# A change to a kernel

A Trainium2 kernel in raw Bass. Each change is traced through the code before it is run; then its result is given, and at the end why.

## The inputs

From the reference program:

~~~python
kernel_name = 'mk_macaron_d2_jaxref_r8_4ea749'
~~~

The reference program's inputs, by name, type and shape:

~~~text
L0_attn_x: float32 [8, 256, 128]
L0_attn_time_decay: float32 [128]
L0_attn_time_first: float32 [128]
L0_attn_W_tm: float32 [128, 384]
L0_attn_g1: float32 [128]
L0_attn_b1: float32 [128]
L0_attn_tmk: float32 [1, 1, 128]
L0_attn_tmv: float32 [1, 1, 128]
L0_attn_tmr: float32 [1, 1, 128]
L0_attn_W_cm: float32 [128, 512]
L0_attn_W_cp: float32 [512, 128]
L0_attn_g2: float32 [128]
L0_attn_b2: float32 [128]
L0_attn_cmk: float32 [1, 1, 128]
L0_attn_cmr: float32 [1, 1, 128]
L0_ffn_w_router: float32 [128, 8]
L0_ffn_fc1_w: float32 [8, 128, 256]
L0_ffn_fc2_w: float32 [8, 128, 128]
L0_ffn_gate_w: float32 [128, 256]
L0_ffn_up_w: float32 [128, 256]
L0_ffn_down_w: float32 [256, 128]
L1_attn_W_in: float32 [256, 128]
L1_attn_W_dt: float32 [16, 128]
L1_attn_b_dt: float32 [16]
L1_attn_W_B: float32 [1024, 128]
L1_attn_W_C: float32 [1024, 128]
L1_attn_W_out: float32 [128, 128]
L1_attn_A_log: float32 [16]
L1_ffn_w12: float32 [8, 256, 128]
L1_ffn_w3: float32 [8, 128, 128]
L1_ffn_shared_w1: float32 [512, 128]
L1_ffn_shared_w2: float32 [512, 128]
L1_ffn_shared_w3: float32 [128, 512]
L1_ffn_router_w: float32 [8, 128]
L1_ffn_expert_bias: float32 [8]
~~~

## The kernel

This version passes the check below. Parts that the changes do not touch are left out, as marked.

~~~python
from contextlib import ExitStack
import concourse.bass as bass
from concourse import mybir
ALU = mybir.AluOpType
ACT = mybir.ActivationFunctionType
AX = mybir.AxisListType
F32 = mybir.dt.float32
F32R = mybir.dt.float32r
BF16 = mybir.dt.bfloat16
U32 = mybir.dt.uint32
P = 128
BATCH, SEQ = 8, 256
TOKENS = BATCH * SEQ
TILES = TOKENS // P
BT = 4
BLK = BT * P
NBLK = TILES // BT
EXPERTS = 8
# ... lines 19 to 22 left out
        self.sem = sem
        self.base = 0
    def at(self, value):
        least = value if isinstance(value, int) else value.min_val
        assert least + self.base > 0
        return value + self.base
# ... lines 29 to 35 left out
class RawWeights:
    def __init__(self, sb, c, tag, jobs, extra=(), one_semaphore=True, raws=None):
        self.jobs, self.extra = jobs, extra
        self.raws = raws or [sb(f"{tag}_rawbuf{k}", [P] + list(j[0]), F32)[:] for k, j in enumerate(jobs)]
# ... lines 40 to 44 left out
    def load(self, sp, some=slice(None)):
        for (shape, parts, hi, lo), raw, (count, total) in list(zip(self.jobs, self.raws, self.arrived))[some]:
# ... lines 47 to 53 left out
def split_hi(nc, act, c, job):
    (shape, parts, hi, lo), raw, (count, total) = job
    act.wait_ge(count.sem, count.at(total))
    nc.scalar.copy(hi, raw).then_inc(c["raw_hi"].sem, 1)
# ... lines 58 to 61 left out
def three_pass(pe, out, weights, moving, start, stop):
    pe.matmul(out, weights[0], moving[0], start=start, stop=False)
    pe.matmul(out, weights[0], moving[1], start=False, stop=False)
    return pe.matmul(out, weights[1], moving[0], start=False, stop=stop)
class FfnKind:
    def __init__(self, weights, softmax, bias=None):
        self.w, self.softmax, self.bias = weights, softmax, bias
        self.units, self.shared = weights.units, weights.shared
def ffn_stream(nc, tag, counts, spare, sb, ps, x, xt, consts, kinds, gate_dram, norm, loads=(), splits=(), out_dram=None, entry=None, begun=False, heads=False, opening=None):
    splits = split_jobs(splits)
    OWN = len(opening[0].jobs) if opening else 0
    LEAD, BEHIND = 4, 2
    ROWS = 4
    RING = 5
    BLOCKS = NBLK * len(kinds)
# ... lines 77 to 88 stand in the diff
    c = counts
    credit = {"down": RING, "sil": 2, "p1": 2, "hhi": RING, "hlo": RING, "prod": 4, "acc_s": 1, "ot": 1, "out": 1, "gts": 1,
              "store": 1, "xt": 1, "lgs": 1}
    for name, k in credit.items():
# ... lines 93 to 95 left out
    def unit(n, u):
        S, U = kind(n).shared, kind(n).units
        if n < BLOCKS - 1:
# ... lines 99 to 108 left out
    def soft(n):
        return n < BLOCKS and kind(n).softmax
    def step(n, k):
# ... lines 112 to 114 left out
        return (n + 1, k - U) if n + 1 < BLOCKS else None
    def cols(n):
        return bass.ts(n % NBLK, BLK)
    def tile_of(n, j):
        return n % NBLK * BT + j
    with ExitStack() as ctx:
        def tile(name, shape, dt=F32):
            return ctx.enter_context(sb(f"{tag}_{name}", shape, dt))
        stats, moments, veps, rstd, xn = (norm[n] for n in ("stats", "moments", "veps", "rstd", "xn"))
        logits_t = tile("logits_t", [EXPERTS, BLK])
        key = tile("key", [P, BT, EXPERTS])
        th = tile("th", [P, BT, EXPERTS])
# ... lines 127 to 136 left out
        gate_row = tile("gate_row", [P, ROWS, BLK])
        sil = tile("sil", [P, 2, BLK])
        p1 = tile("p1", [P, 2, BLK])
        prod = tile("prod", [P, RING, BLK])
        hhi = tile("hhi", [P, RING, BLK], F32R)
        hlo = tile("hlo", [P, RING, BLK], F32R)
        acc_s = tile("acc_s", [P, BLK])
        ps_a = ctx.enter_context(ps(f"{tag}_ps_a", [P, 2, BLK], F32))
        ps_b = ctx.enter_context(ps(f"{tag}_ps_b", [P, 2, BLK], F32))
        ps_acc = ctx.enter_context(ps(f"{tag}_ps_acc", [P, BLK], F32))
        ps_t = ctx.enter_context(ps(f"{tag}_ps_t", [P, BLK], F32))
        ps_l = ctx.enter_context(ps(f"{tag}_ps_l", [P, BLK], F32))
        ps_o = ctx.enter_context(ps(f"{tag}_ps_o", [P, BLK], F32))
        block = ctx.enter_context(nc.Block())
        gates_w = gates[:].rearrange("p e j -> p j e")
        rank = consts["iota8"]
        def few(t):
            return t.unsqueeze(2).broadcast_to([P, BT, EXPERTS])
        def turned_logits():
            return ps_t[:, 0:BT * EXPERTS].rearrange("p (j e) -> p j e", j=BT)
        @block.tensor
        def _(pe):
# ... lines 159 to 181 left out
            def turn_x(n):
                pe.wait_ge(c["xn"].sem, c["xn"].at(n + 1))
                pe.wait_ge(c["gts"].sem, c["gts"].at(min(n, BLOCKS)))
                if n > BLOCKS:
                    pe.wait_ge(c["xlo"].sem, c["xlo"].at(n))
                for j in range(BT):
                    last = pe.transpose(ps_t[:, bass.ts(j, P)], xn[:, j], consts["ident"][:])
                last.then_inc(c["xt"].sem, 1)
            def route(n):
                xs = [xhi[:, cols(n)], xlo[:, cols(n)]]
                pe.wait_ge(c["xlo"].sem, c["xlo"].at(n + 1))
                pe.wait_ge(c["lgs"].sem, c["lgs"].at(n))
                three_pass(pe, ps_l[0:EXPERTS, :], [t[:] for t in kind(n).w.router], xs, True, True).then_inc(c["lg"].sem, 1)
            def turn_logits(n):
                pe.wait_ge(c["lgs"].sem, c["lgs"].at(n + 1))
                for j in range(BT):
                    last = pe.transpose(ps_t[:, bass.ts(j, EXPERTS)], logits_t[:, bass.ts(j, P)],
                                        consts["ident"][0:EXPERTS, 0:EXPERTS])
                last.then_inc(c["lgt"].sem, 1)
            def turn_gates(n):
# ... lines 202 to 207 stand in the diff
                for j in range(BT):
                    last = pe.transpose(ps_o[:, bass.ts(j, P)], acc_s[:, bass.ts(j, P)], consts["ident"][:])
                last.then_inc(c["ot"].sem, 1)
            def body(n):
                U = kind(n).units
                for p in range(U):
# ... lines 214 to 219 left out
                    if n + 1 < BLOCKS:
# ... lines 221 to 223 left out
                            turn_gates(n + 1)
                    if n + 2 < HEADED and p == (6 if soft(n + 1) else 7):
                        turn_x(n + 2)
                    if n + 2 < BLOCKS and p == U - 1:
# ... lines 228 to 233 stand in the diff
                pe.wait_ge(c["filled"].sem, c["filled"].at(4))
            if not begun:
                turn_x(0)
            split_up_to(2)
# ... lines 238 to 241 left out
            up(0, 2)
            turn_gates(0)
            turn_x(1)
            up(0, 3)
# ... lines 246 to 251 stand in the diff
            def gate(n, u):
                g = at_unit(n, u)
                act.wait_ge(c["a"].sem, c["a"].at(g + 1))
                act.wait_ge(c["p1"].sem, c["p1"].at(g - 1))
                nc.scalar.activation(sil[:, u % 2], ps_a[:, u % 2], ACT.Silu).then_inc(c["sil"].sem, 1)
            def high(n, u):
# ... lines 258 to 263 left out
                nc.scalar.copy(hhi[:, u % R], prod[:, u % R]).then_inc(c["hhi"].sem, 1)
            def high_x(n):
                act.wait_ge(c["xt"].sem, c["xt"].at(n + 1))
                nc.scalar.copy(xhi[:, cols(n)], ps_t[:]).then_inc(c["xhi"].sem, 1)
            def take_logits(n):
                act.wait_ge(c["lg"].sem, c["lg"].at(n + 1))
                nc.scalar.copy(logits_t[:], ps_l[0:EXPERTS, :]).then_inc(c["lgs"].sem, 1)
            def tanh(n):
                if kind(n).softmax:
                    act.wait_ge(c["gap"].sem, c["gap"].at(n + 1))
                    nc.scalar.activation(gth[:], gap[:], ACT.Tanh, scale=0.5).then_inc(c["gth"].sem, 1)
                else:
                    act.wait_ge(c["lgt"].sem, c["lgt"].at(n + 1))
                    nc.scalar.activation(th[:], turned_logits(), ACT.Tanh, scale=0.5).then_inc(c["gth"].sem, 1)
            def take_gates(n):
                act.wait_ge(c["gt"].sem, c["gt"].at(n + 1))
                act.wait_ge(c["store"].sem, c["store"].at(n))
                nc.scalar.copy(gates_t[:], ps_t[0:EXPERTS * BT, 0:P]).then_inc(c["gts"].sem, 1)
            def take_out(n):
                act.wait_ge(c["down"].sem, c["down"].at(at_unit(n, kind(n).units)))
                act.wait_ge(c["ot"].sem, c["ot"].at(n))
                nc.scalar.copy(acc_s[:], ps_acc[:]).then_inc(c["acc_s"].sem, 1)
            def body(n):
                U = kind(n).units
                for p in range(U):
# ... lines 289 to 293 left out
                    if n + 1 < BLOCKS:
# ... lines 295 to 301 left out
                        high_x(n + 2)
                    if heads and (n, p) == (BLOCKS - 1, 10):
                        high_x(BLOCKS + 2)
                    for k in SPLITS.get((n, p), ()) if splits else ():
# ... lines 306 to 311 stand in the diff
                last = apply_norm(nc, x, entry, m, which)
                if which:
                    last.then_inc(c["r_tok"].sem, 1)
            def own(k):
# ... lines 316 to 334 left out
            for n in range(BLOCKS):
                body(n)
        @block.vector
        def _(dve):
# ... lines 339 to 355 left out
            def measure(n):
                if n >= NBLK:
                    dve.wait_ge(c["out"].sem, c["out"].at(n - NBLK + 1))
                for j in range(BT):
                    last = nc.vector.bn_stats(stats[:, j], x[:, tile_of(n, j)])
                last.then_inc(c["stats"].sem, 1)
                dve.wait_ge(c["stats"].sem, c["stats"].at(n + 1))
                for j in range(BT):
                    last = nc.vector.bn_aggr(moments[:, j], stats[:, j])
                last.then_inc(c["moments"].sem, 1)
# ... lines 366 to 403 left out
            def add_out(n):
                dve.wait_ge(c["ot"].sem, c["ot"].at(n + 1))
                xb = x[:, bass.ts(n % NBLK, BT)]
                nc.vector.scalar_tensor_tensor(out=xb, in0=ps_o[:].rearrange("p (j c) -> p j c", j=BT), scalar=0.5,
                                               in1=xb, op0=ALU.mult, op1=ALU.add).then_inc(c["out"].sem, 1)
            def body(n):
                U = kind(n).units
                for p in range(U):
# ... lines 412 to 418 left out
                    if n + 1 < BLOCKS and p == (1 if kind(n + 1).softmax else 2):
# ... lines 420 to 425 left out
                    if n + 3 < HEADED and p == U - 2:
                        measure(n + 3)
                    if heads and n == BLOCKS - 1:
                        if p == 5:
                            measure(BLOCKS + 2)
                        if p == 8:
                            normal(BLOCKS + 2)
                        if p == 10:
                            low_x(BLOCKS + 2)
                    if entry:
                        next_stage(n, p)
                    for k in DVE_SPLITS.get((n, p), ()) if splits else ():
                        split_lo(nc, dve, c, splits[k], k)
            def next_stats(m):
                take_stats(nc, x, entry, m).then_inc(c["r_st"].sem, 1)
                dve.wait_ge(c["r_st"].sem, c["r_st"].at(m + 1))
                take_moments(nc, entry, m).then_inc(c["r_mom"].sem, 1)
# ... lines 443 to 449 stand in the diff
                if opening:
                    split_lo(nc, dve, c, splits[k], k)
            def landed(k):
# ... lines 453 to 456 left out
            if not begun:
                landed(0)
                measure(0)
# ... lines 460 to 463 left out
                if not opening:
                    measure(1)
                low_x(0)
                if opening:
                    landed(1)
                    measure(1)
            own(3)
            normal(1)
            if not opening:
                measure(2)
# ... lines 474 to 476 left out
            if opening:
                landed(2)
                measure(2)
# ... lines 480 to 485 left out
            for n in range(BLOCKS):
                body(n)
            add_out(BLOCKS - 1)
        @block.gpsimd
        def _(pool):
# ... lines 491 to 498 left out
            def scale(n):
# ... lines 500 to 502 left out
                G.tensor_tensor(rstd[:], veps[:], consts["minus_half"][:, 0:BT], ALU.pow).then_inc(c["rstd"].sem, 1)
            def weights(n):
# ... lines 505 to 542 left out
            if opening:
                G.memset(consts["ident"][:], 0.0).then_inc(c["filled"].sem, 1)
                G.memset(consts["minus_half"][:], -0.5).then_inc(c["filled"].sem, 1)
# ... lines 546 to 563 left out
        def _(sp):
            def rows(n, between=None):
                part = n % NBLK
                sp.wait_ge(c["gts"].sem, c["gts"].at(n + 1))
                sp.dma_start(gate_dram[bass.ts(part, EXPERTS * BT)], gates_t[:]).then_inc(c["stored"].sem, 16)
                sp.wait_ge(c["stored"].sem, c["stored"].at(n * 16 + 16))
                sp.sem_inc(c["store"].sem, 1)
                for e in range(EXPERTS):
# ... lines 572 to 577 left out
                    sp.dma_start(gate_row[:, e % ROWS], source.broadcast_to([P, BLK])).then_inc(c[f"row{e % ROWS}"].sem, 16)
# ... lines 579 to 605 left out
    for n in range(BLOCKS):
# ... lines 607 to 625 left out
def take_stats(nc, x, entry, m):
    for j in range(m * BT, m * BT + BT):
        last = nc.vector.bn_stats(entry["stats"][:, j], x[:, j])
    return last
def take_moments(nc, entry, m):
    for j in range(m * BT, m * BT + BT):
        last = nc.vector.bn_aggr(entry["mom"][:, j], entry["stats"][:, j])
    return last
def scale_norms(nc, pool, c, consts, entry, m):
    G = nc.gpsimd
    some = slice(BT * m, BT * (m + 1))
    r, mean, var = entry["rs"][:, m], entry["mom"][:, some, 0], entry["mom"][:, some, 1]
# ... lines 638 to 642 left out
    G.tensor_tensor(r[:, 2:4].rearrange("p a b -> p (a b)"), r[:, 0:2].rearrange("p a b -> p (a b)"),
                    consts["minus_half"][:, 0:2 * BT], ALU.pow).then_inc(c["r_c1"].sem, 1)
    pool.wait_ge(c["r_c1"].sem, c["r_c1"].at(2 * m + 2))
    G.tensor_tensor(r[:, 5:7], r[:, 2:4], r[:, 4:5].broadcast_to([P, 2, BT]), ALU.mult).then_inc(c["r_rs"].sem, 1)
def apply_norm(nc, x, entry, m, which):
    dst, scale, bias = (("ytok", 2, 5), ("ztok", 3, 6))[which]
    for j in range(BT):
        r = entry["rs"][:, m]
# ... lines 651 to 656 stand in the diff
    for dst, src in (("omk", "tmk"), ("omv", "tmv"), ("omr", "tmr"), ("omck", "cmk"), ("omcr", "cmr")):
        last = V.tensor_scalar(v[dst], v[src], -1.0, 1.0, ALU.mult, ALU.add)
    last.then_inc(c["r_om"].sem, 1)
    V.tensor_tensor(v["nuwh"], v["u"], v["w"], ALU.add).then_inc(c["r_uw"].sem, 1)
    dve.wait_ge(c["r_uw"].sem, c["r_uw"].at(1))
    V.tensor_scalar(v["nuwh"], v["nuwh"], -0.5, None, ALU.mult).then_inc(c["r_vec"].sem, 1)
def prepare_mixing(nc, dve, c, v, consts, entry, w):
    V = nc.vector
    dve.wait_ge(c["r_om"].sem, c["r_om"].at(1))
    for q, om in enumerate(("omk", "omv", "omr")):
        V.tensor_scalar(entry["diag"][:, q], consts["ident"][:], v[om], None, ALU.mult)
    V.tensor_scalar(entry["half_ident"][:], consts["ident"][:], 0.5, None, ALU.mult)
    V.tensor_tensor(w["tm"][:], w["tm"][:], w["tmrow"][:], ALU.mult).then_inc(c["r_prep"].sem, 1)
def rwkv_phase(nc, counts, spare, sb, ps, x, xt, consts, w, v, entry, norm):
    LOW = -1e38
    NS = BLK // SEQ
    T1 = SEQ + 1
    GROWN = 4
    c = counts
    with ExitStack() as ctx:
        def one(name, shape, dt=F32):
            return ctx.enter_context(sb(f"rw_{name}", shape, dt))
        def tiles(name, shape, dt=F32):
            return [one(f"{name}{h}", shape, dt) for h in range(2)]
# ... lines 681 to 693 stand in the diff
            return t.rearrange("p (b t) -> p b t", b=NS)
        def mid(buf):
            return buf[:, :, 1:T1]
        def prev(buf):
            return buf[:, :, 0:SEQ]
        def key_bank(m):
            return mixed[2 * (m % 2)]
        def val_bank(m):
            return mixed[2 * (m % 2) + 1]
        def gate_of(m):
            return ztok[m][:].rearrange("p j c -> p (j c)")
        def kk_bank(n):
            return grown[1 - n % 2]
        @block.tensor
        def _(pe):
            def turn_in(m):
                h = m % 2
                pe.wait_ge(c["r_tok"].sem, c["r_tok"].at(m + 1))
                if m >= 2:
                    pe.wait_ge(c["r_tok2"].sem, c["r_tok2"].at(m - 1))
                    pe.wait_ge(c["r_zf2"].sem, c["r_zf2"].at(m - 1))
                for src, bank in ((ytok, key_bank(m)), (ztok, val_bank(m))):
                    for j in range(BT):
                        last = pe.transpose(bank[:, bass.ts(j, P)], src[m][:, j], ident[:])
# ... lines 718 to 728 stand in the diff
            def mix_val(m):
                mix(m, 1, val_bank(m)).then_inc(c["r_v"].sem, 1)
            def mix_rec(m):
                if m:
                    pe.wait_ge(c["r_tr"].sem, c["r_tr"].at(m))
                mix(m, 2, mixed[4]).then_inc(c["r_r"].sem, 1)
            def turn_x2(m):
# ... lines 736 to 738 left out
                for j in range(BT):
                    b, s = j // 2, j % 2
                    last = pe.transpose(key_bank(m)[:, bass.ts(j, P)], x2[h][:, b, 1 + s * P:1 + (s + 1) * P], ident[:])
                last.then_inc(c["r_t2"].sem, 1)
            def turn_z2(m):
# ... lines 744 to 746 left out
                for j in range(BT):
                    last = pe.transpose(val_bank(m)[:, bass.ts(j, P)], ytok[m][:, j], ident[:])
# ... lines 749 to 755 left out
            def shrink(n):
# ... lines 757 to 760 left out
                pe.matmul(grown[2][:], w["cp"][:, j], sq[n % 2][:], start=j == 0, stop=j == GROWN - 1).then_inc(c["r_vv"].sem, 1)
            def turn_out(m):
                h = m % 2
                pe.wait_ge(c["r_gate"].sem, c["r_gate"].at(m + 1))
                for j in range(BT):
                    b, s = j // 2, j % 2
                    part = grown[2][:, bass.ts(j, P)]
                    pe.matmul(part, x2[h][:, b, 1 + s * P:1 + (s + 1) * P], ident[:], start=True, stop=False)
                    last = pe.matmul(part, tg[h][:, bass.ts(j, P)], half_ident[:], start=False, stop=True)
                last.then_inc(c["r_ot"].sem, 1)
            def head_turn(m):
                pe.wait_ge(c["xn"].sem, c["xn"].at(m + 1))
                pe.wait_ge(c["r_tr"].sem, c["r_tr"].at(NBLK))
# ... lines 774 to 784 stand in the diff
            turn_x2(0)
            turn_z2(0)
            turn_x2(1)
            turn_in(2)
            grow(0)
            grow(1)
            mix_key(2)
# ... lines 792 to 796 left out
            mix_rec(2)
            turn_in(3)
            grow(4)
            shrink(2)
            mix_key(3)
# ... lines 802 to 805 left out
            mix_rec(3)
# ... lines 807 to 833 left out
            shrink(14)
            shrink(15)
            head_turn(0)
            turn_out(3)
# ... lines 838 to 857 stand in the diff
                if m >= 2:
                    act.wait_ge(c["r_x2"].sem, c["r_x2"].at(m - 1))
                A(zf[h][:], val_bank(m)[:], ACT.Identity, bias=v["b1"], scale=v["g1"]).then_inc(c["r_zf"].sem, 1)
            def decays(m):
                h = m % 2
                act.wait_ge(c["r_low"].sem, c["r_low"].at(m + 1))
                A(t1[h][:], t1[h][:], ACT.Exp)
                A(t2[h][:], t2[h][:], ACT.Exp, scale=-1.0).then_inc(c["r_d"].sem, 1)
            def logs(m):
                h = m % 2
                act.wait_ge(c["r_S"].sem, c["r_S"].at(m + 1))
                A(sums[h][:, 1:1 + BLK], sums[h][:, 1:1 + BLK], ACT.Ln).then_inc(c["r_ln"].sem, 1)
            def factors(m):
                h = m % 2
                act.wait_ge(c["r_low2"].sem, c["r_low2"].at(m + 1))
                A(t1[h][:], t1[h][:], ACT.Exp)
                A(t2[h][:], t2[h][:], ACT.Exp, scale=-1.0).then_inc(c["r_e"].sem, 1)
            def thresh(m):
# ... lines 876 to 879 left out
                A(th[h][:], gam[h][:], ACT.Tanh, bias=v["nuwh"], scale=0.5).then_inc(c["r_th"].sem, 1)
            def receive(m):
# ... lines 882 to 885 left out
                A(gate_of(m), mixed[4][:], ACT.Tanh, scale=0.5).then_inc(c["r_tr"].sem, 1)
            def shifted_k(m):
# ... lines 888 to 891 left out
                A(seqs(xpk[h][:]), prev(x2[h]), ACT.Copy, scale=v["omck"]).then_inc(c["r_xk"].sem, 1)
            def shifted_r(m):
# ... lines 894 to 897 left out
                A(seqs(xpr[h][:]), prev(x2[h]), ACT.Copy, scale=v["omcr"]).then_inc(c["r_xr"].sem, 1)
            def tokens2(m):
# ... lines 900 to 903 left out
                for j in range(BT):
                    last = A(ytok[m][:, j], key_bank(m)[:, bass.ts(j, P)], ACT.Identity, bias=rs[h][:, 3, j:j + 1],
                             scale=rs[h][:, 1, j:j + 1])
                last.then_inc(c["r_tok2"].sem, 1)
            def take_z2(m):
# ... lines 909 to 913 left out
                A(zf2[h][:], val_bank(m)[:], ACT.Identity, bias=v["b2"], scale=v["g2"]).then_inc(c["r_zf2"].sem, 1)
            def receive2(m):
                h = m % 2
                act.wait_ge(c["r_rr"].sem, c["r_rr"].at(m + 1))
                A(xpr[h][:], xpr[h][:], ACT.Tanh, scale=0.5).then_inc(c["r_tr2"].sem, 1)
            def head_high(m):
# ... lines 920 to 931 stand in the diff
            decays(1)
            factors(0)
# ... lines 934 to 941 stand in the diff
            take_z(2)
            take_y(2)
            shifted_r(0)
            shifted_r(1)
# ... lines 946 to 951 stand in the diff
            take_z(3)
            take_y(3)
            logs(2)
            receive2(1)
# ... lines 956 to 974 left out
        def _(dve):
            V = nc.vector
            def measure(m):
                take_stats(nc, x, entry, m).then_inc(c["r_st"].sem, 1)
                dve.wait_ge(c["r_st"].sem, c["r_st"].at(m + 1))
                take_moments(nc, entry, m).then_inc(c["r_mom"].sem, 1)
            def running_max(m):
                h = m % 2
                dve.wait_ge(c["r_k"].sem, c["r_k"].at(m + 1))
                for b in range(NS):
                    last = V.tensor_tensor_scan(mx[h][:, b, 1:T1], v["w"].broadcast_to([P, SEQ]),
                                                seqs(key_bank(m)[:])[:, b], LOW, ALU.add, ALU.max)
                last.then_inc(c["r_M"].sem, 1)
            def lead(m):
# ... lines 989 to 992 left out
                V.scalar_tensor_tensor(out=seqs(gam[h][:]), in0=prev(mx[h]), scalar=v["w"], in1=seqs(key_bank(m)[:]),
                                       op0=ALU.add, op1=ALU.subtract).then_inc(c["r_g"].sem, 1)
            def parts(m):
# ... lines 996 to 998 left out
                V.tensor_scalar(t2[h][:], gam[h][:], 0.0, None, ALU.max).then_inc(c["r_low"].sem, 1)
            def total(m):
                h = m % 2
                dve.wait_ge(c["r_d"].sem, c["r_d"].at(m + 1))
                V.tensor_tensor_scan(sums[h][:, 1:1 + BLK], t1[h][:], t2[h][:], 0.0, ALU.mult, ALU.add).then_inc(c["r_S"].sem, 1)
            def lead2(m):
                h = m % 2
                dve.wait_ge(c["r_ln"].sem, c["r_ln"].at(m + 1))
                V.tensor_tensor(gam[h][:], gam[h][:], sums[h][:, 0:BLK], ALU.add).then_inc(c["r_g2"].sem, 1)
            def parts2(m):
# ... lines 1009 to 1011 left out
                V.tensor_scalar(t2[h][:], gam[h][:], 0.0, None, ALU.max).then_inc(c["r_low2"].sem, 1)
            def numerator(m):
# ... lines 1014 to 1016 left out
                V.tensor_tensor(t2[h][:], t2[h][:], val_bank(m)[:], ALU.mult).then_inc(c["r_ev"].sem, 1)
            def numerators(m):
                h = m % 2
                dve.wait_ge(c["r_ev"].sem, c["r_ev"].at(m + 1))
                V.tensor_tensor_scan(aa[h][:, 1:1 + BLK], t1[h][:], t2[h][:], 0.0, ALU.mult, ALU.add).then_inc(c["r_aa"].sem, 1)
            def apart(m):
                h = m % 2
                dve.wait_ge(c["r_aa"].sem, c["r_aa"].at(m + 1))
                V.tensor_tensor(t1[h][:], aa[h][:, 0:BLK], val_bank(m)[:], ALU.subtract).then_inc(c["r_q"].sem, 1)
# ... lines 1026 to 1049 left out
            def wrap(m):
                h = m % 2
                dve.wait_ge(c["r_x2"].sem, c["r_x2"].at(m + 1))
                V.tensor_copy(x2[h][:, :, 0:1], x2[h][:, :, SEQ:T1]).then_inc(c["r_wrap"].sem, 1)
# ... lines 1054 to 1082 left out
            def gated(m):
# ... lines 1084 to 1088 left out
                V.scalar_tensor_tensor(out=tg[h][:], in0=xpr[h][:], scalar=1.0, in1=grown[2][:], op0=ALU.add,
                                       op1=ALU.mult).then_inc(c["r_gate"].sem, 1)
            def add_out(m):
                dve.wait_ge(c["r_ot"].sem, c["r_ot"].at(m + 1))
                xb = x[:, bass.ts(m, BT)]
                V.tensor_tensor(xb, grown[2][:].rearrange("p (j c) -> p j c", j=BT), xb, ALU.add).then_inc(c["r_out"].sem, 1)
# ... lines 1095 to 1112 left out
            def head_low(m):
                dve.wait_ge(c["xhi"].sem, c["xhi"].at(m + 1))
                some = bass.ts(m, BLK)
                V.tensor_tensor(xt[1][:, some], mixed[4][:], xt[0][:, some].bitcast(F32), ALU.subtract).then_inc(c["xlo"].sem, 1)
            dve.wait_ge(c["r_vec"].sem, c["r_vec"].at(1))
            for h in range(2):
# ... lines 1119 to 1128 stand in the diff
            parts(1)
            lead2(0)
            parts2(0)
            total(1)
# ... lines 1133 to 1231 left out
        def _(pool):
            G = nc.gpsimd
            half = consts["minus_half"]
            def scale(m):
# ... lines 1236 to 1272 left out
def mamba_phase(nc, counts, spare, sb, ps, x, xt, consts, w, v, keep, spent):
# ... lines 1274 to 1280 left out
    with ExitStack() as ctx:
        def one(name, shape, dt=F32):
            return ctx.enter_context(sb(f"mb_{name}", shape, dt))
        def tiles(name, shape, dt=F32):
            return [one(f"{name}{h}", shape, dt) for h in range(2)]
# ... lines 1286 to 1293 left out
        yo, ytok = one("yo", [P, P]), one("ytok", [P, 2, P])
# ... lines 1295 to 1324 left out
        ident = consts["ident"]
# ... lines 1326 to 1498 left out
        def _(act):
            A = nc.scalar.activation
            def take_bc(h, m, k, bank):
                act.wait_ge(c["m_bc"].sem, c["m_bc"].at(m * 4 + (k + 1)))
                nc.scalar.copy(bc[h][:, PIECES[k]], bank[:]).then_inc(c["m_bh"].sem, 1)
            def take_yt(h, m):
                act.wait_ge(c["m_Y"].sem, c["m_Y"].at(m * 4 + 4))
                nc.scalar.copy(yt[:], ps_yt[:, 0:3]).then_inc(c["m_yc"].sem, 1)
            def take_y(h, m):
                act.wait_ge(c["m_yT"].sem, c["m_yT"].at(m + 1))
                nc.scalar.copy(yT[0][:], ps_turn).then_inc(c["m_yh"].sem, 1)
            def section(h, m, first=False, more=True):
                for q in range(GROUPS):
                    for t in range(2):
# ... lines 1513 to 1515 left out
                        if t == 0:
                            act.wait_ge(c["m_CB"].sem, c["m_CB"].at(g + 1))
                            nc.scalar.copy(off[q % 2][:], half(q, 0, more)[:, :, P:SEQ]).then_inc(c["m_off"].sem, 1)
# ... lines 1519 to 1524 left out
            def take_x():
                act.wait_ge(c["m_t"].sem, c["m_t"].at(1))
                nc.scalar.copy(xt[0][:, bass.ts(3, BLK)], ps_y[:].rearrange("p j c -> p (j c)")).then_inc(c["m_xh"].sem, 1)
            def take_in(k):
# ... lines 1529 to 1531 left out
                A(zs[:, tiles2], ps_in[k % 2][:, :, P:2 * P], ACT.Copy, scale=0.5).then_inc(c["m_zs"].sem, 1)
            def bend(k):
                act.wait_ge(c["m_zs"].sem, c["m_zs"].at(2 * k + 2))
                A(bent[k][:], zs[:, bass.ts(k, BT)], ACT.Tanh).then_inc(c["m_th"].sem, 1)
            def take_sums(g):
# ... lines 1537 to 1539 left out
                nc.scalar.copy(first[g % 2], sums_of[g][:].rearrange("p t l -> p (t l)")).then_inc(c["m_H"].sem, 1)
# ... lines 1541 to 1548 left out
            A(na[:], na[:], ACT.Ln, bias=1.0).then_inc(c["m_ln"].sem, 1)
# ... lines 1550 to 1553 left out
            nc.scalar.copy(spread_rows(wide[0], 1)[:, LATE], compact(cut_p[0], 1)[:, LATE]).then_inc(c["m_wide"].sem, 1)
# ... lines 1555 to 1574 left out
        def _(dve):
            V = nc.vector
            def row_masks():
# ... lines 1578 to 1583 left out
                V.tensor_reduce(own[:], ident[:].rearrange("p (g k) -> p k g", k=4), AX.X, ALU.add).then_inc(c["m_mask"].sem, 1)
# ... lines 1585 to 1632 left out
            def gated(h, m):
# ... lines 1634 to 1639 left out
                V.tensor_tensor(ytok[:, 1], yo[:], zs[:, m * 2 + 1], ALU.mult).then_inc(c["m_yt"].sem, 1)
# ... lines 1641 to 1718 left out
        def _(pool):
# ... lines 1720 to 1735 left out
            def ranges(h, m):
# ... lines 1737 to 1743 left out
                G.tensor_copy(rows[h][:], starts[:, bass.ds(m * 2, 2)]).then_inc(c["m_mv"].sem, 1)
# ... lines 1745 to 1753 left out
            G.tensor_tensor(rs[:, 1], rs[:, 0], consts["minus_half"][:, 0:BT], ALU.pow).then_inc(c["m_rs"].sem, 1)
            pool.wait_ge(c["m_tok"].sem, c["m_tok"].at(1))
            G.memset(consts["gt_f"][:], 1.0)
            G.memset(consts["le_f"][:], 1.0).then_inc(c["filled"].sem, 1)
# ... lines 1758 to 1785 left out
def program(nc, a, out):
    with ExitStack() as ctx:
        def sb(name, shape, dt):
            return ctx.enter_context(nc.sbuf_tensor(name, shape, dt))
        def sem(name):
            return ctx.enter_context(nc.semaphore(name))
        x = sb("x", [P, TILES, P], F32)
        xt = [sb(f"xt_{s}", [P, TOKENS], F32R) for s in ("hi", "lo")]
        consts = {
            "ident": sb("ident", [P, P], F32),
# ... lines 1796 to 1798 left out
        bias = sb("bias", [P, EXPERTS], F32)
# ... lines 1800 to 1805 left out
        counts.update({n: Count(sem(n)) for n in RWKV_SEMS})
        counts.update({n: counts[spent] if spent else Count(sem(n)) for n, spent in zip(MAMBA_SEMS, SPENT)})
# ... lines 1808 to 1823 left out
        def ps(name, shape, dt):
            return nc.psum_tensor(name, shape, dt)
        def scoped(name, shape, dt):
            return nc.sbuf_tensor(name, shape, dt)
        def owned(scope):
            return lambda name, shape, dt: scope.enter_context(nc.sbuf_tensor(name, shape, dt))
# ... lines 1830 to 1846 left out
        layer0 = ctx.enter_context(ExitStack())
        w0 = FfnWeights(owned(layer0), "w0", 2)
# ... lines 1849 to 1858 left out
        rwkv_scope = layer0.enter_context(ExitStack())
        rw = {n: owned(rwkv_scope)(f"rw_{n}", [P, k, P], F32) for n, k in (("tm", 3), ("cm", 4), ("cp", 4), ("tmrow", 3))}
        names = {"w": "time_decay", "u": "time_first", "g1": "g1", "b1": "b1", "g2": "g2", "b2": "b2", "tmk": "tmk",
                 "tmv": "tmv", "tmr": "tmr", "cmk": "cmk", "cmr": "cmr"}
        vec = owned(rwkv_scope)("rw_vec", [P, len(names) + 6], F32)
        v = {n: vec[:, k:k + 1] for k, n in enumerate(list(names) + ["omk", "omv", "omr", "omck", "omcr", "nuwh"])}
        vectors = []
        for n, full in names.items():
            d = a["L0_attn_" + full]
            d = d.rearrange("(p q) -> p q", q=1) if len(d.shape) == 1 else d.rearrange("q r p -> p (q r)")
            vectors.append((v[n], d))
        entry = {n: owned(rwkv_scope)("rw_" + n, shape, F32) for n, shape in (
# ... lines 1871 to 1877 stand in the diff
        vectors.append((bias[:], a["L1_ffn_expert_bias"].rearrange("(a e) -> a e", a=1).broadcast_to([P, EXPERTS])))
        rw_set = RawWeights(None, counts, "rw", [
            ((3, P), [(lambda r: r.rearrange("p q c -> p (q c)"), a["L0_attn_W_tm"])], None, None),
            ((4, P), [(lambda r: r.rearrange("p q c -> p (q c)"), a["L0_attn_W_cm"])], None, None),
            ((4, P), [(whole, a["L0_attn_W_cp"].rearrange("(q p) c -> p q c", p=P))], None, None),
        ], vectors, raws=[rw[n][:] for n in ("tm", "cm", "cp")])
        v["landed"] = rw_set.arrived[0][1]
        w1_set = RawWeights(owned(raw_scope), counts, "w1", w1_jobs, one_semaphore=False)
# ... lines 1886 to 1890 left out
        def mamba_stage():
            with ExitStack() as scope:
                keep = owned(scope)
                kept.update(zs=keep("mb_zs", [P, TILES, P], F32),
                            u=stage_b[:, 0:TILES * HEADS].rearrange("p (t h) -> p t h", h=HEADS))
                mv = dict(mb_vec, neg_a=keep("mb_nega", [P, HEADS], F32))
                cm = dict(consts)
# ... lines 1898 to 1901 left out
                mamba_phase(nc, counts, spare, scoped, ps, x, xt, cm, mb_w, mv, kept, w0.down)
# ... lines 1903 to 1905 left out
        def ffn_kind(stage):
            return FfnKind(w0, True) if stage == "ffn0" else FfnKind(w1, False, bias)
        for k, stage in enumerate(STAGES):
# ... lines 1909 to 1913 left out
            if stage[:3] == "ffn" and (k == 0 or STAGES[k - 1][:3] != "ffn"):
# ... lines 1915 to 1918 left out
                ffn_stream(nc, f"p{k}", counts, spare, scoped, ps, x, xt, consts, [ffn_kind(n) for n in stages], gate_dram, norm,
                           loads=(lambda sp: w1_set.load(sp, slice(0, 4)), load_rest, mb.load) if k == 0 else (),
                           opening=(w0_set, x_dram, lambda sp: rw_set.load(sp, slice(None, 0))) if k == 0 else None,
                           splits=(w0_set, w1_set) if k == 0 else (mb,) if later == "mamba" else (), heads=later == "mamba", entry=entry if k == 0 else None, begun=k > 0 and STAGES[k - 1] == "rwkv",
# ... lines 1923 to 1958 left out
~~~

## The check

Each version is built for the chip and then run in the instruction-level simulator with its race detector on. The run must end, and the outputs must be finite and agree with the reference within bounds. A version can fail by a data race, a semaphore race, a deadlock, NaN or inf, wrong values, a read of memory that it has not written, or a refusal by the build. The simulator fills memory that was never written with NaN and refuses most reads of bytes that still belong to an earlier tile.

## Change 1, to the kernel above

~~~diff
--- before.py
+++ after.py
@@ -77,12 +77,12 @@
     if heads:
         POOL_SPLITS, DVE_SPLITS = {(4, 8): (0, 1, 2), (5, 8): (3,), (6, 8): (4,)}, {}
     else:
-        POOL_SPLITS, DVE_SPLITS = {(1, 6): (0,), (1, 7): (1,), (1, 8): (2,)}, {(2, 6): (3,), (3, 6): (4,), (3, 8): (5,)}
+        POOL_SPLITS, DVE_SPLITS = {(1, 6): (0,), (1, 7): (1,), (1, 8): (2,)}, {(2, 6): (3,), (3, 2): (4,), (3, 4): (5,)}
     HEADED = BLOCKS + 2 if heads else BLOCKS
     POOL_SPLITS, DVE_SPLITS = [{at: tuple(OWN + k for k in some) for at, some in t.items()} for t in (POOL_SPLITS, DVE_SPLITS)]
     SPLITS = {**POOL_SPLITS, **DVE_SPLITS}
     TAIL = BLOCKS - 1
-    NEXT_STATS = {(TAIL - 1, 3): 0, (TAIL - 1, 5): 1, (TAIL, 8): 2}
+    NEXT_STATS = {(TAIL - 1, 3): 0, (TAIL - 1, 5): 1, (TAIL, 6): 2}
     NEXT_SCALES = {(TAIL - 1, 6): 0, (TAIL - 1, 7): 1, (TAIL, 8): 2}
     NEXT_ROWS = {(TAIL - 1, 8): (0, 0), (TAIL - 1, 9): (0, 1), (TAIL, 1): (1, 0), (TAIL, 3): (1, 1)}
     xhi, xlo = xt
@@ -202,6 +202,19 @@
                 pe.wait_ge(c["gates"].sem, c["gates"].at(n + 1))
                 pe.transpose(ps_t[0:EXPERTS * BT, 0:P], gates[:].rearrange("p e j -> p (e j)"),
                              consts["ident"][:]).then_inc(c["gt"].sem, 1)
+            def next_turn():
+                pe.wait_ge(c["r_tok"].sem, c["r_tok"].at(1))
+                pe.wait_ge(c["gts"].sem, c["gts"].at(BLOCKS))
+                pe.wait_ge(c["lgs"].sem, c["lgs"].at(BLOCKS))
+                for src, bank in (("ytok", ps_t), ("ztok", ps_l)):
+                    for j in range(BT):
+                        last = pe.transpose(bank[:, bass.ts(j, P)], entry[src][0][:, j], consts["ident"][:])
+                last.then_inc(c["r_tt"].sem, 1)
+            def next_mix():
+                pe.wait_ge(c["r_prep"].sem, c["r_prep"].at(1))
+                pe.wait_ge(c["r_y0"].sem, c["r_y0"].at(1))
+                pe.wait_ge(c["r_zf"].sem, c["r_zf"].at(1))
+                mix_block(pe, entry, ps_t, 0, entry["y0"], entry["zf"]).then_inc(c["r_k"].sem, 1)
             def turn_out(n):
                 pe.wait_ge(c["acc_s"].sem, c["acc_s"].at(n + 1))
                 pe.wait_ge(c["out"].sem, c["out"].at(n))
@@ -228,6 +241,8 @@
                         route(n + 2)
                     if heads and (n, p) == (BLOCKS - 1, 9):
                         turn_x(BLOCKS + 2)
+                    if entry and (n, p) == (TAIL, 3):
+                        next_turn()
             for name, k in credit.items():
                 pe.sem_inc(c[name].sem, k)
             if opening:
@@ -246,6 +261,8 @@
             route(1)
             for n in range(BLOCKS):
                 body(n)
+            if entry:
+                next_mix()
             turn_out(BLOCKS - 1)
         @block.scalar
         def _(act):
@@ -306,6 +323,14 @@
                         split_hi(nc, act, c, splits[k])
                     if entry and (n, p) in NEXT_ROWS:
                         next_rows(*NEXT_ROWS[n, p])
+                    if entry and (n, p) == (TAIL, 5):
+                        act.wait_ge(c["r_tt"].sem, c["r_tt"].at(1))
+                        take_turned(nc, entry["y0"], ps_t).then_inc(c["r_y0"].sem, 1)
+                    if entry and (n, p) == (TAIL, 6):
+                        act.wait_ge(c["r_vec"].sem, c["r_vec"].at(1))
+                        v = entry["vec"]
+                        nc.scalar.activation(entry["zf"][:], ps_l[:], ACT.Identity, bias=v["b1"],
+                                             scale=v["g1"]).then_inc(c["r_zf"].sem, 1)
                 take_out(n)
             def next_rows(m, which):
                 act.wait_ge(c["r_rs"].sem, c["r_rs"].at(m + 1))
@@ -443,7 +468,7 @@
             def next_stage(n, p):
                 if (n, p) in NEXT_STATS:
                     next_stats(NEXT_STATS[n, p])
-                if (n, p) == (TAIL, 8):
+                if (n, p) == (TAIL, 5):
                     prepare_vectors(nc, dve, c, entry["vec"])
                     prepare_mixing(nc, dve, c, entry["vec"], consts, entry, entry["weights"])
             def own(k):
@@ -651,6 +676,14 @@
         last = nc.scalar.activation(entry[dst][m][:, j], x[:, m * BT + j], ACT.Identity, bias=r[:, bias, j:j + 1],
                                     scale=r[:, scale, j:j + 1])
     return last
+def mix_block(pe, entry, bank, q, y0, zf):
+    sequences = bank[:].rearrange("p (b t) -> p b t", t=SEQ)
+    pe.matmul(bank[:], entry["weights"]["tm"][:, q], zf[:], start=True, stop=False)
+    return pe.matmul(sequences, entry["diag"][:, q], y0[:, :, 0:SEQ], start=False, stop=True)
+def take_turned(nc, y0, bank):
+    sequences = bank[:].rearrange("p (b t) -> p b t", t=SEQ)
+    nc.scalar.copy(y0[:, :, 1:SEQ + 1], sequences)
+    return nc.scalar.copy(y0[:, :, 0:1], sequences[:, :, 0:1])
 def prepare_vectors(nc, dve, c, v):
     V = nc.vector
     dve.wait_ge(c["rw_raw"].sem, c["rw_raw"].at(v["landed"]))
@@ -681,13 +714,15 @@
         stats1, mom1, rs1, ytok, ztok, diag, half_ident = (entry[n] for n in (
             "stats", "mom", "rs", "ytok", "ztok", "diag", "half_ident"))
         stats, mom, rs = tiles("stat2", [P, BT, 6]), tiles("mom2", [P, BT, 2]), tiles("rs2", [P, 4, BT])
-        y0, mx, x2 = (tiles(n, [P, NS, T1]) for n in ("y0", "mx", "x2"))
-        zf, gam, t1, t2, th = (tiles(n, [P, BLK]) for n in ("zf", "gam", "t1", "t2", "th"))
+        mx, x2 = (tiles(n, [P, NS, T1]) for n in ("mx", "x2"))
+        gam, t1, t2, th = (tiles(n, [P, BLK]) for n in ("gam", "t1", "t2", "th"))
+        y0, zf = [entry["y0"], one("y01", [P, NS, T1])], [entry["zf"], one("zf1", [P, BLK])]
         sums, aa = (tiles(n, [P, 1 + BLK]) for n in ("sums", "aa"))
         zf2, xpk, xpr, tg = (tiles(n, [P, BLK]) for n in ("zf2", "xpk", "xpr", "tg"))
         kx, sq = tiles("kx", [P, BLK]), tiles("sq", [P, BLK])
-        mixed = [ctx.enter_context(ps(f"rw_m{k}", [P, BLK], F32)) for k in range(5)]
-        grown = [ctx.enter_context(ps(f"rw_g{k}", [P, BLK], F32)) for k in range(3)]
+        banks = {n: ctx.enter_context(ps(f"rw_{n}", [P, BLK], F32)) for n in ("m2", "m3", "m4", "g0", "g1", "m0", "m1", "g2")}
+        mixed = [banks[f"m{k}"] for k in range(5)]
+        grown = [banks[f"g{k}"] for k in range(3)]
         block = ctx.enter_context(nc.Block())
         ident = consts["ident"]
         def seqs(t):
@@ -718,11 +753,8 @@
                 last.then_inc(c["r_tt"].sem, 1)
             def mix(m, q, bank):
                 h = m % 2
-                pe.matmul(bank[:], w["tm"][:, q], zf[h][:], start=True, stop=False)
-                return pe.matmul(seqs(bank[:]), diag[:, q], prev(y0[h]), start=False, stop=True)
+                return mix_block(pe, entry, bank, q, y0[h], zf[h])
             def mix_key(m):
-                if m == 0:
-                    pe.wait_ge(c["r_prep"].sem, c["r_prep"].at(1))
                 pe.wait_ge(c["r_y0"].sem, c["r_y0"].at(m + 1))
                 pe.wait_ge(c["r_zf"].sem, c["r_zf"].at(m + 1))
                 mix(m, 0, key_bank(m)).then_inc(c["r_k"].sem, 1)
@@ -774,11 +806,9 @@
                 for j in range(BT):
                     last = pe.transpose(mixed[4][:, bass.ts(j, P)], norm["xn"][:, j], ident[:])
                 last.then_inc(c["xt"].sem, 1)
-            turn_in(0)
             turn_in(1)
-            mix_key(0)
+            mix_rec(0)
             mix_key(1)
-            mix_rec(0)
             mix_val(0)
             mix_rec(1)
             mix_val(1)
@@ -838,20 +868,19 @@
         @block.scalar
         def _(act):
             A = nc.scalar.activation
-            def tokens(m):
-                h = m % 2
+            def tokens(m, which):
                 act.wait_ge(c["r_rs"].sem, c["r_rs"].at(m + 1))
                 if m >= 2:
                     act.wait_ge(c["r_tt"].sem, c["r_tt"].at(m - 1))
-                apply_norm(nc, x, entry, m, 0)
-                apply_norm(nc, x, entry, m, 1).then_inc(c["r_tok"].sem, 1)
+                last = apply_norm(nc, x, entry, m, which)
+                if which:
+                    last.then_inc(c["r_tok"].sem, 1)
             def take_y(m):
                 h = m % 2
                 act.wait_ge(c["r_tt"].sem, c["r_tt"].at(m + 1))
                 if m >= 2:
                     act.wait_ge(c["r_x2"].sem, c["r_x2"].at(m - 1))
-                nc.scalar.copy(mid(y0[h]), seqs(key_bank(m)[:]))
-                nc.scalar.copy(y0[h][:, :, 0:1], seqs(key_bank(m)[:])[:, :, 0:1]).then_inc(c["r_y0"].sem, 1)
+                take_turned(nc, y0[h], key_bank(m)).then_inc(c["r_y0"].sem, 1)
             def take_z(m):
                 h = m % 2
                 act.wait_ge(c["r_tt"].sem, c["r_tt"].at(m + 1))
@@ -920,12 +949,8 @@
                 act.wait_ge(c["xt"].sem, c["xt"].at(m + 1))
                 nc.scalar.copy(xt[0][:, bass.ts(m, BLK)], mixed[4][:]).then_inc(c["xhi"].sem, 1)
             act.wait_ge(c["r_vec"].sem, c["r_vec"].at(1))
-            tokens(2)
-            take_y(0)
-            take_z(0)
             take_y(1)
             take_z(1)
-            tokens(3)
             decays(0)
             receive(0)
             logs(0)
@@ -934,8 +959,11 @@
             thresh(0)
             logs(1)
             receive(1)
+            tokens(2, 0)
             thresh(1)
             factors(1)
+            tokens(2, 1)
+            tokens(3, 0)
             tokens2(0)
             shifted_k(0)
             take_z2(0)
@@ -946,6 +974,7 @@
             shifted_k(1)
             tokens2(1)
             decays(2)
+            tokens(3, 1)
             take_z2(1)
             receive(2)
             receive2(0)
@@ -1119,10 +1148,10 @@
                 V.memset(mx[h][:, :, 0:1], LOW)
                 V.memset(sums[h][:, 0:1], 0.0)
                 V.memset(aa[h][:, 0:1], 0.0)
-            measure(3)
             running_max(0)
             lead(0)
             parts(0)
+            measure(3)
             running_max(1)
             total(0)
             lead(1)
@@ -1871,7 +1900,8 @@
             ("stats", [P, TILES, 6]), ("mom", [P, TILES, 2]), ("rs", [P, NBLK, 7, BT]), ("diag", [P, 3, P]), ("half_ident", [P, P]))}
         for n in ("ytok", "ztok"):
             entry[n] = [owned(rwkv_scope)(f"rw_{n}{h}", [P, BT, P], F32) for h in range(NBLK)]
-        entry.update(vec=v, weights=rw)
+        entry.update(vec=v, weights=rw, y0=owned(rwkv_scope)("rw_y00", [P, BT * P // SEQ, SEQ + 1], F32),
+                     zf=owned(rwkv_scope)("rw_zf0", [P, BLK], F32))
         raw_scope = rwkv_scope.enter_context(ExitStack())
         for q, n in enumerate(("tmk", "tmv", "tmr")):
             vectors.append((rw["tmrow"][:, q], a["L0_attn_" + n].rearrange("q r p -> q (r p)").broadcast_to([P, P])))
~~~

### Trace

1. Hunks in order.
 - DVE_SPLITS jobs 4 and 5 move from (3,6),(3,8) to (3,2),(3,4). NEXT_STATS m=2 moves from (TAIL,8) to (TAIL,6).
 - PE gains `next_turn` (ps_t, ps_l, r_tt) and `next_mix` (ps_t, r_k), called at (TAIL,3) and after the body loop.
 - ACT gains y0 at (TAIL,5) and zf at (TAIL,6), incrementing r_y0 and r_zf.
 - DVE vector and mixing preparation moves from (TAIL,8) to (TAIL,5).
 - Helpers `mix_block` and `take_turned` appear.
 - In rwkv, y0[0] and zf[0] come from `entry`, and the PSUM allocation order changes.
 - PE drops turn_in(0), mix_key(0) and the r_prep wait; mix_rec(0) precedes mix_key(1).
 - ACT drops take_y(0)/take_z(0) and splits tokens(2), tokens(3) into later halves. DVE moves measure(3) behind parts(0).
 - `entry` gains y0 [128,2,257] and zf [128,512].

2. Do the banks line up across the phases? The ffn order is ps_a (2 banks), ps_b (2), ps_acc, ps_t, ps_l, ps_o, hence offsets 0-1, 2-3, 4, 5, 6, 7. The new rwkv order is m2, m3, m4, g0, g1, m0, m1, g2, one bank each. So m0 is bank 5, equal to ps_t, and m1 is bank 6, equal to ps_l. `key_bank(0)` is mixed[0], exactly where `next_mix` left its product. All eight banks are used in both phases, so offsets follow from stack order if both start at the same base. The bytes read by running_max(0) are those written under the name ps_t.

3. Are ps_t and ps_l free at (TAIL,3)? The last ps_t reader in the stream is `take_gates(TAIL)`, whose increment `next_turn` awaits as gts.at(BLOCKS), with the credit held in the base. The logits readers feed gates, which `turn_gates` awaited before that. xhi and low_x reads precede route(TAIL), which waited xlo.at(BLOCKS). ps_l is read by `take_logits`, covered by lgs.at(BLOCKS). Without heads, HEADED is BLOCKS, so no later turn_x touches ps_t. Every earlier reader is ordered.

4. Sources of `next_turn`: r_tok.at(1) comes from NEXT_ROWS (TAIL-1,9), which = 1. ytok[0] is written by the earlier (0,0) call on the same ACT queue; the Trainium skill gives ACT strict FIFO. The increment r_tt = 1 sits on the last of eight transposes, and TensorE matmuls complete in program order, so both banks are done. ACT at (TAIL,5) waits r_tt.at(1), two positions later than the PE's (TAIL,3).

5. Trip through y0, zf and the mix. `take_turned` views ps_t as [128,2,256] and writes columns 1:257, then column 0; shapes match entry y0, with 4*128//256 = 2. Each of columns 0..256 is written, and the matmul reads 0..255. zf reads ps_l with b1 and g1 after r_vec.at(1); those DMAs landed before DVE passed rw_raw. `next_mix` waits r_prep, r_y0 and r_zf, so tm, diag, y0 and zf are written and ps_t has been read. Its first matmul has start=True over the full bank; the second accumulates over the same 512 columns. r_k becomes 1.

6. Deadlock through ACT (TAIL,6) waiting for r_vec? DVE increments it at (TAIL,5), after rw_raw. The dependence is on an earlier position of the DVE body; the exact unit lookahead (lines 289-301, 412-418) is left out. PE reaches next_mix after all its body work and waits on DVE (TAIL,5) and ACT (TAIL,6). Neither printed action needs turn_out(TAIL), which comes after. No cycle in the printed lines.

7. NEXT_STATS at (TAIL,6): is add_out(2) behind it? `next_stats` has no wait on out. The call for m=1 at (TAIL-1,5) needs add_out(1) in the same body position arrangement, one block earlier. Position 6 is later than 5, so m=2 has at least that spacing. Pool's scale at (TAIL,8) still follows. This likely closes, the add_out line itself being left out.

8. Splits at (3,2) and (3,4): the order 3, 4, 5 is preserved in ACT through `SPLITS` and in DVE through `DVE_SPLITS`. The arrival of jobs 4 and 5 depends on `load_rest` in SP, whose placement is left out. Waits on count.sem remain, so data cannot be read early; only a wait cycle would be a danger, and no printed line shows one.

9. rwkv counts: turn_in(1) waits r_tok.at(2), from (TAIL,3). It raises r_tt to 2, and take_y(1)/take_z(1) wait r_tt at 2. r_y0, r_zf and r_k then go to 2. Totals of four per semaphore are kept, so the bases of reused semaphores stay valid. mix_rec(0) has no printed wait of its own for y0 or zf, but the same PE queue passed r_y0, r_zf and r_prep in next_mix. mix_val(0) overwrites m1, whose reader is covered by r_zf.

10. mix_rec(1) waits r_tr.at(1). receive(0) on ACT follows decays(0), which needs DVE parts(0), which needs r_k = 1, already met. mix_rec(0) was issued earlier, so the chain ends.

11. Delayed tokens: turn_in(2) needs r_tok 3 and r_zf2 1. tokens(2,1) precedes take_z2(0), which turn_in(2) already needed. turn_in(3) needs r_tok 4. Does tokens(3,1) behind decays(2) create a cycle? turn_in(3) also waits `r_zf2 ... at(m - 1)` = 2, from take_z2(1), which already stands behind decays(2). The new dependency is earlier than an existing one. It closes firmly.

12. tokens(3,0) waits r_rs.at(4), from DVE measure(3) and pool scale(3). measure(3) stands after parts(0), before total(0); ACT's logs(0) already needs total(0). Its x block 3 was completed in the previous phase. lead(0) reads memset column 0 of mx behind r_M, incremented by a later DVE instruction.

13. Space: the ffn phase grows by 2056 + 2048 = 4104 bytes per partition, while rwkv stays level. The total cannot be formed from the printed lines. Operands are legal: fp32 transposes and matmuls into PSUM, ACT reading PSUM.

14. Forecast: no fault follows from the printed lines. The riskiest access is running_max(0) reading m0 for bytes written as ps_t; the new bank order and r_k = 1 close it. Residual doubt is SBUF room and unseen SP and body ordering.

Verdict before the run: it passes the check (chance of passing: 77 in 100).

### Result

The version read memory that it had not written, or went out of bounds.

~~~text
RuntimeError: Attempt to read data for psum tensor rw_m0 (id: 12) accessed memory that's potentially conflicting with
  - p0_ps_t (line 147, 
~~~

## Trying a fix

The message, cut after its line 147, reports a read through `rw_m0` of bytes that still belong to `p0_ps_t`. `next_mix` writes the product through `ps_t`. That tensor's scope then ends, and `rwkv_phase` allocates a new tensor, `rw_m0`, at the same bank. `mix_key(0)` is gone, so nothing writes `rw_m0` before `running_max(0)` reads `key_bank(0)`. The added `banks` order lines up addresses but does not transfer ownership. A repair can keep one tensor alive from the write to the reads. Restoring `mix_key(0)` would cure the read but undo the early product. `rw_m1` does not share the slip: `ps_l` is read inside the first phase, and `mix_val(0)` rewrites the bank. `y0` and `zf` already live in `entry`.

~~~diff
--- before.py
+++ after.py
@@ -142,8 +142,10 @@
         hlo = tile("hlo", [P, RING, BLK], F32R)
         acc_s = tile("acc_s", [P, BLK])
+        ps_t = (entry["held"] if entry else ctx).enter_context(ps(f"{tag}_ps_t", [P, BLK], F32))
+        if entry:
+            entry["key_bank"] = ps_t
         ps_a = ctx.enter_context(ps(f"{tag}_ps_a", [P, 2, BLK], F32))
         ps_b = ctx.enter_context(ps(f"{tag}_ps_b", [P, 2, BLK], F32))
         ps_acc = ctx.enter_context(ps(f"{tag}_ps_acc", [P, BLK], F32))
-        ps_t = ctx.enter_context(ps(f"{tag}_ps_t", [P, BLK], F32))
         ps_l = ctx.enter_context(ps(f"{tag}_ps_l", [P, BLK], F32))
         ps_o = ctx.enter_context(ps(f"{tag}_ps_o", [P, BLK], F32))
@@ -721,5 +723,7 @@
         zf2, xpk, xpr, tg = (tiles(n, [P, BLK]) for n in ("zf2", "xpk", "xpr", "tg"))
         kx, sq = tiles("kx", [P, BLK]), tiles("sq", [P, BLK])
-        banks = {n: ctx.enter_context(ps(f"rw_{n}", [P, BLK], F32)) for n in ("m2", "m3", "m4", "g0", "g1", "m0", "m1", "g2")}
+        ctx.enter_context(entry["held"])
+        banks = {n: ctx.enter_context(ps(f"rw_{n}", [P, BLK], F32)) for n in ("m2", "m3", "m4", "g0", "g1", "m1", "g2")}
+        banks["m0"] = entry["key_bank"]
         mixed = [banks[f"m{k}"] for k in range(5)]
         grown = [banks[f"g{k}"] for k in range(3)]
@@ -1902,5 +1906,5 @@
             entry[n] = [owned(rwkv_scope)(f"rw_{n}{h}", [P, BT, P], F32) for h in range(NBLK)]
         entry.update(vec=v, weights=rw, y0=owned(rwkv_scope)("rw_y00", [P, BT * P // SEQ, SEQ + 1], F32),
-                     zf=owned(rwkv_scope)("rw_zf0", [P, BLK], F32))
+                     zf=owned(rwkv_scope)("rw_zf0", [P, BLK], F32), held=ExitStack())
         raw_scope = rwkv_scope.enter_context(ExitStack())
         for q, n in enumerate(("tmk", "tmv", "tmr")):
~~~

The product and every later use of `mixed[0]` now go through one live tensor. PSUM stays at eight banks: one held and seven new in each of the first two phases. Allocating `ps_t` first lets the others close above it, and `ctx` closes `held` after the mixing phase. The first boundary keeps its bank pairing. The remaining risks are bank pairing with the mamba phase, whose allocations are left out, and a later fault so far hidden. Chance of passing: 80 in 100.

The patched version passed the check.

The check passes, so `ps_t` may serve as `mixed[0]` across both phases. This removes the refusal: writer and reader share a tensor that stays alive between them. It adds no wait and keeps the early product and the rest of the change. The instructions and their order stay as they were and only the banks differ, so the patch satisfies the checker and mends nothing that a chip would meet. Banks are renumbered, in later feed-forward streams too, because `ps_t` is now allocated first. The printed lines show no other place to mend. The patched version was not run on a chip.

## Why change 1 failed

The check's own text decides the case: the simulator "refuses most reads of bytes that still belong to an earlier tile". Before the change, `turn_in(0)` and `mix_key(0)` wrote block 0's bank under its rwkv name.

On a chip the name does not exist: by the Trainium skill's PSUM page data persist until overwritten, and `r_k` orders the read after the write. The objection is the checker's only.

The trace in hindsight. Step 2 is true but stops short. It found the very overlap and closed with "The bytes read by running_max(0) are those written under the name ps_t", and did not ask whether the read is allowed. Step 14 is the false one: it named this access as the riskiest and closed it with "the new bank order and r_k = 1", which settle address and order but not ownership. The patched version adds no ordering and passes, so order was not what was missing.

Step 12 rests in part on lines left out: the wait on `r_M` in `lead(0)` is not printed. Step 11's comparison "earlier than an existing one" does hold, since `tokens(3, 1)` stands before `take_z2(1)`. The growth of 4104 bytes in step 13 is right.

To carry over. When a change carries data from one phase to the next in PSUM, check that the reader uses the tensor that the writer wrote; a second allocation at the same address makes this simulator refuse the read, however well the semaphores order it.
